# A change to a kernel

A Trainium2 kernel in raw Bass. Each change is traced through the code before it is run; then its result is given, and at the end why.

## The inputs

The reference program's inputs, by name, type and shape:

~~~text
x: float32 [16, 256, 256]
ctx_1024: float32 [16, 120, 256]
mask_Bx1xSxS2_ik1: int32 [16, 1, 256, 120]
L0_attn_pos_emb: float32 [2048, 256]
L0_attn_global_memory: float32 [1, 64, 256]
L0_attn_conv_w: float32 [256, 256, 4]
L0_attn_conv_b: float32 [256]
L0_attn_gate_w: float32 [512, 256]
L0_attn_gate_b: float32 [256]
L0_attn_out_w: float32 [256, 256]
L0_attn_out_b: float32 [256]
L0_xattn_Wq: float32 [256, 256]
L0_xattn_Wk: float32 [256, 256]
L0_xattn_Wv: float32 [256, 256]
L0_xattn_Wo: float32 [256, 256]
L0_ffn_router_w: float32 [8, 256]
L0_ffn_w1: float32 [8, 512, 256]
L0_ffn_w2: float32 [8, 256, 512]
L0_ffn_w3: float32 [8, 512, 256]
~~~

## The kernel

This version passes the check below. Parts that the changes do not touch are left out, as marked.

~~~python
from contextlib import ExitStack
import numpy as np
import concourse.bass as bass
from concourse import mybir
F32 = mybir.dt.float32
BF16 = mybir.dt.bfloat16
I32 = mybir.dt.int32
U32 = mybir.dt.uint32
ALU = mybir.AluOpType
ACT = mybir.ActivationFunctionType
AX_X = mybir.AxisListType.X
P = 128
D = 256
DT = D // P
H = 16
HD = D // H
HU = H // DT
NB = 16
S = 256
# ... lines 20 to 23 left out
KX = 120
E = 8
# ... lines 26 to 38 left out
Q_PARTS = (0, 0, 0, 1, 1, 2)
K_PARTS = (0, 1, 2, 0, 1, 0)
SLOTS = len(Q_PARTS)
KS = SLOTS * HD
KX_ROWS = KS + HU
class Memory:
    def __init__(self, nc, a, ctx):
# ... lines 46 to 48 left out
        self.neg_ident = self.sb("neg_ident", [P, P], BF16)
        self.eps = self.sb("eps", [P, 4])
        self.scores = [self.ps(f"ps_scores{i}", [P, HU, P]) for i in range(2)]
        self.turn = self.ps("ps_turn", [P, HU, P])
# ... lines 53 to 65 left out
        self.cross_in, self.q_made, self.q_read, self.q_stored, self.mask_in, self.zero_done = (
            self.sem(n) for n in ("cross_in", "q_made", "q_read", "q_stored", "mask_in", "zero_done"))
        self.q_stacked, self.k_stacked = ([self.sem(f"{n}{i}") for i in range(3)] for n in ("q_stacked", "k_stacked"))
# ... lines 69 to 71 left out
    def sb(self, name, shape, dt=F32, ctx=None):
        return (ctx or self.ctx).enter_context(self.nc.sbuf_tensor(name, shape, dt))
    def ps(self, name, shape):
        return self.ctx.enter_context(self.nc.psum_tensor(name, shape, F32))
    def sem(self, name):
        return self.ctx.enter_context(self.nc.semaphore(name))
# ... lines 78 to 87 left out
def self_attention(m, ctx):
    nc, a = m.nc, m.a
    sb = lambda n, s, dt=F32: m.sb(n, s, dt, ctx)
    sem = lambda n: m.sem("sa_" + n)
    UPR = 2 * DT * NT
    OPR = UPR // 2
    R = 2
    NP = NB // R
    GK = 3 * G
    pos = sb("pos", [P, NT, D])
    conv_w = m.taps
    conv_b = sb("conv_b", [P, D])
    gate_w = sb("gate_w", [P, 2 * DT, D])
    gate_b = sb("gate_b", [P, DT])
    out_w = sb("out_w", [P, DT, D])
    out_b = sb("out_b", [P, D])
    w = [sb(f"w{i}", [P, NT, D]) for i in range(4)]
    wT = sb("wT", [P, DT, R, S])
    wp = sb("wp", [P, 3, DT, R, S], BF16)
    rest = sb("rest", [P, DT, S])
    gn = sb("gn", [P, D])
# ... lines 109 to 111 left out
    qs, ks = ([first[:].rearrange("k (h r t) -> k h r t", h=H, r=R), sb(n, [k, H, R, S], BF16)[:]]
              for first, n, k in ((m.q_stack, "qs1", KX_ROWS), (m.k_stack, "ks1", KS)))
    gs = [sb(f"gs{i}", [KX_ROWS, H, GK], BF16) for i in range(2)]
    vl = [sb(f"vl{i}", [P, NT, H, 2 * HD]) for i in range(2)]
    vg = [sb(f"vg{i}", [P, H, 2 * HD]) for i in range(2)]
# ... lines 117 to 120 left out
    att = [[sb(f"att{n}{kind}", [P, D]) for kind in range(2)] for n in range(NT)]
    memory = att[1][1]
    attT = sb("attT", [P, 2 * DT, S])
    tanhT = sb("tanhT", [P, DT, S])
# ... lines 125 to 142 stand in the diff
        sem(n) for n in ("stepped", "mv_done", "rstd_done", "norm_done", "w_done"))
    wT_made, wT_read, w_first, w_split = (sem(n) for n in ("wT_made", "wT_read", "w_first", "w_split"))
    row0_stored, w_stored = sem("row0_stored"), sem("w_stored")
    row0_stacked, w_stacked, g_stacked = (
        [sem(f"{n}{i}") for i in range(3)] for n in ("row0_stacked", "w_stacked", "g_stacked"))
    vl_done, xb_done, vg_done = sem("vl_done"), sem("xb_done"), sem("vg_done")
    mem_made, mem_read, conv_made, conv_read, gT_made, gT_read = (
        sem(n) for n in ("mem_made", "mem_read", "conv_made", "conv_read", "gT_made", "gT_read"))
    g_first, g_split, g_stored = (sem(n) for n in ("g_first", "g_split", "g_stored"))
    scored, maxed, shifted, exped, valued, out_copied = (
        sem(n) for n in ("scored", "maxed", "shifted", "exped", "valued", "out_copied"))
    max_turned, max_copied = sem("max_turned"), sem("max_copied")
    back_made, back_read, att_made, att_read = (
        sem(n) for n in ("back_made", "back_read", "att_made", "att_read"))
    gate_made, diff_done, tanh_done, half_done, mixed, proj_made, proj_read = (
        sem(n) for n in ("gate_made", "diff_done", "tanh_done", "half_done", "mixed", "proj_made", "proj_read"))
    ctx_in = [sem("ctx_in0"), sem("ctx_in1")]
# ... lines 160 to 166 stand in the diff
    def global_unit(b, s):
        return UPR // 2 * b + s // 2
    def sync_program(sp):
        x_t = a["x"].rearrange("b (n p) d -> p (b n) d", p=P)
# ... lines 171 to 175 left out
        def stack(dst, scratch, parts, loaded, before, under_way, paced=True):
            for s, part in enumerate(parts):
                if paced and (s > 2 or under_way):
                    sp.wait_ge(loaded[s % 3], before + 16 * (s // 3))
                sp.dma_start(dst[s:KS:SLOTS], scratch[part].rearrange("(h d) t -> d h t", d=HD))\
                    .then_inc(loaded[s % 3], 16)
        def stack_first_pair(r, stored, stacked, paced):
            rows = w_scr[0][:, :, r * S:(r + 1) * S]
            sp.wait_ge(w_split, 3 * r + 3)
            sp.dma_start(rows.rearrange("c (k p) t -> p c k t", p=P), wp[:, :, :, r, :]).then_inc(stored, 16)
            sp.wait_ge(stored, 16)
            stack(qs[0][:, :, r, :], rows, Q_PARTS, stacked, 0, False, paced)
            if r > 0:
                stack(ks[0][:, :, r, :], rows, K_PARTS, stacked, 32, True, paced)
        def stack_w(p):
            i = p % 2
            sp.wait_ge(w_split, 3 * R * (p + 1))
# ... lines 193 to 197 left out
            if p > 1:
                sp.wait_ge(shifted, R * UPR * (p - 1))
            stack(qs[i].rearrange("k h r t -> k h (r t)"), w_scr[i], Q_PARTS, w_stacked, 64 * p, False)
            stack(ks[i].rearrange("k h r t -> k h (r t)"), w_scr[i], K_PARTS, w_stacked, 64 * p + 32, True)
        def stack_g(p):
            i = p % 2
            sp.wait_ge(g_split, 3 * p + 3)
            if p > 0:
                for loaded in g_stacked:
                    sp.wait_ge(loaded, 32 * p)
            sp.dma_start(g_scr[i].rearrange("c (k p) t -> p c k t", p=P), gp[:]).then_inc(g_stored, 16)
# ... lines 209 to 215 stand in the diff
            sp.dma_start(ctx_n[c % 2][:], a["ctx"][c]).then_inc(ctx_in[c % 2], 16)
        def store_keys_values(c):
            sp.wait_ge(k_split, 3 * c + 3)
            sp.dma_start(m.k_scr[:, :, c, :].rearrange("c (k p) t -> p c k t", p=P), kp[:]).then_inc(k_stored, 16)
# ... lines 220 to 229 left out
        def stack_cross_keys():
            sp.wait_ge(k_stored, 16 * R)
            sp.wait_ge(shifted, R * UPR * (NP - 1))
            for s, part in enumerate(K_PARTS):
                if s > 2:
                    sp.wait_ge(m.k_stacked[s % 3], 16)
                sp.dma_start(m.ks[0][s:KS:SLOTS].rearrange("k h r t -> k h (r t)"),
                             m.k_scr[part, :, 0:R, :].rearrange("(h d) r t -> d h (r t)", d=HD))\
                    .then_inc(m.k_stacked[s % 3], 16)
        def stack_cross_queries(r):
            sp.wait_ge(w_split, 3 * (NB + r) + 3)
            sp.dma_start(m.q_scr[r].rearrange("c (k p) t -> p c k t", p=P), wp[:, :, :, r, :]).then_inc(m.q_stored, 16)
            sp.wait_ge(m.q_stored, 16 * r + 16)
            stack(m.qs[r], m.q_scr[r], Q_PARTS, m.q_stacked, 32 * r, r > 0)
        sp.dma_start(m.xres[:, 0:NT, :], x_t[:, 0:NT, :]).then_inc(x_first, 16)
        sp.dma_start(pos[:], a["pos_emb"][0:S].rearrange("(n p) d -> p n d", p=P)).then_inc(first_in, 16)
        sp.dma_start(m.ident[:], a["ident"]).then_inc(first_in, 16)
# ... lines 247 to 263 stand in the diff
        for p in range(1, NP):
            if p < NP - 1:
                load_x(p + 1)
            stack_w(p)
# ... lines 268 to 284 left out
    def gpsimd_program(pool):
        def deviations(c):
# ... lines 287 to 292 left out
            pool.tensor_tensor(rstd[i][:], rstd[i][:], m.eps[:, 0:1].unsqueeze(1).broadcast_to((P, NT, 1)),
                               ALU.pow).then_inc(rstd_done, 1)
        def add_pos(c):
            pool.wait_ge(norm_done, NT * c + NT)
            pool.tensor_tensor(w[c % 4][:], w[c % 4][:], pos[:], ALU.add).then_inc(w_done, 1)
        def add_out_bias(c):
# ... lines 299 to 309 stand in the diff
            pool.wait_ge(w_split, 3 * c + 2)
            pool.tensor_tensor(wp[:, 2, :, r, :], rest[:], wp[:, 1, :, r, :], ALU.subtract).then_inc(w_split, 1)
        def values_of(c):
            i, g = c % 2, slice(0, G) if c % R == 0 else slice(G, P)
            pool.wait_ge(w_done, c + 1)
            if c > 1:
                pool.wait_ge(valued, UPR * (c - 1))
            pool.tensor_copy(vl[i][:, :, :, 0:HD], w[c % 4][:].rearrange("p n (h d) -> p n h d", d=HD))\
                .then_inc(vl_done, 1)
            pool.wait_ge(conv_read, c // R + 1)
            pool.wait_ge(vl_done, c + 1)
            pool.tensor_copy(vg[i][g, :, 0:HD], gn[g, :].rearrange("p (h d) -> p h d", d=HD)).then_inc(vg_done, 1)
            pool.wait_ge(vg_done, c + 1)
        def split_g(p):
            pool.wait_ge(g_first, p + 1)
            pool.tensor_tensor(grest[:], gT[:], gp[:, 0, :, :], ALU.subtract).then_inc(g_split, 1)
            pool.wait_ge(g_split, 3 * p + 1)
            pool.tensor_copy(gp[:, 1, :, :], grest[:]).then_inc(g_split, 1)
# ... lines 328 to 334 stand in the diff
            pool.wait_ge(k_split, 3 * c + 1)
            pool.tensor_copy(kp[:, 1, :, :], krest[:]).then_inc(k_split, 1)
            pool.wait_ge(k_split, 3 * c + 2)
            pool.tensor_tensor(kp[:, 2, :, :], krest[:], kp[:, 1, :, :], ALU.subtract).then_inc(k_split, 1)
# ... lines 339 to 351 left out
        pool.memset(rowmax[1][:], 0.0).then_inc(pool_set, 1)
# ... lines 353 to 355 left out
        pool.wait_ge(first_in, N_FIRST)
        split_w(1)
        pool.wait_ge(conv_in, N_CONV)
        pool.wait_ge(w_split, 6)
        pool.tensor_copy(vg[0][G:P, :, 0:HD], memory[G:P, :].rearrange("p (h d) -> p h d", d=HD)).then_inc(pool_set, 1)
        pool.wait_ge(pool_set, 9)
        pool.tensor_copy(vg[1][0:G, :, 0:HD], memory[0:G, :].rearrange("p (h d) -> p h d", d=HD)).then_inc(pool_set, 1)
        for i in range(2):
            pool.wait_ge(pool_set, 10 + i)
            pool.tensor_copy(gs[i][KS:, :, :].rearrange("j (f h) g -> j f h g", f=DT),
                             m.ident[KS:KX_ROWS, KS:KX_ROWS].unsqueeze(1).unsqueeze(3).broadcast_to((HU, DT, HU, GK)))\
                .then_inc(pool_set, 1)
# ... lines 368 to 375 stand in the diff
            add_out_bias(c)
        for b in range(NB + 1):
            ahead, nxt, even = b + 3 < NB, b // R + 1 < NP, b % R == 0
# ... lines 379 to 384 left out
            if b + 1 < NB:
                values_of(b + 1)
# ... lines 387 to 403 left out
    def tensor_program(pe):
# ... lines 405 to 434 left out
        def scores(b, s):
            n, kind, f = unit(s)
            p, r, U = b // R, b % R, UPR * b + s
            i = p % 2
            if s == 0 and b == 0:
                for loaded in row0_stacked:
# ... lines 441 to 446 left out
            for h in range(HU):
                mm = pe.matmul(m.scores[0][:, h, :], ks[i][:, f * HU + h, r, n * P:(n + 1) * P],
                               qs[i][0:KS, f * HU + h, r, n * P:(n + 1) * P], start=(h % 4 == 0), stop=False,
                               skip_group_check=True)
            mm.then_inc(scored, 1)
        def queries_scores(b, s):
            n, kind, f = unit(s)
            p, r, U = b // R, b % R, UPR * b + s
            i = p % 2
            if s == 1:
                for loaded in g_stacked:
                    pe.wait_ge(loaded, 32 * p + 32)
            if U > 1:
                pe.wait_ge(maxed, U - 1)
            for h in range(HU):
                mm = pe.matmul(m.turn[:, h, :], qs[i][0:KS, f * HU + h, r, n * P:(n + 1) * P],
                               gs[i][0:KS, f * HU + h, r * G:r * G + P], start=(h % 4 == 0), stop=(h % 4 == 3),
                               skip_group_check=True)
            mm.then_inc(scored, 1)
        def turn_max(b, s):
            U = UPR * b + s
            pe.wait_ge(maxed, U + 1)
            if U > 1:
# ... lines 470 to 477 stand in the diff
            i = p % 2
            pe.wait_ge(max_copied, global_unit(b, s) + 1)
            for h in range(HU):
                mm = pe.matmul(m.scores[1][:, h, :], gs[i][:, f * HU + h, r * G:r * G + P],
                               qs[i][:, f * HU + h, r, n * P:(n + 1) * P], start=(h % 4 == 0), stop=(h % 4 == 3),
                               skip_group_check=True)
            mm.then_inc(shifted, 1)
        def subtract_max(b, s):
            pe.wait_ge(maxed, UPR * b + s + 1)
            for h in range(HU):
                mm = pe.matmul(m.scores[0][:, h, :], rowmax[0][:, h:h + 1].broadcast_to((P, P)),
                               m.neg_ident[:], start=False, stop=(h % 4 == 3), skip_group_check=True)
            mm.then_inc(shifted, 1)
        def values(b, s):
            n, kind, f = unit(s)
            i, U = b % 2, UPR * b + s
            if s == 0:
                pe.wait_ge(vl_done, b + 1)
                pe.wait_ge(vg_done, b + 1)
            if U == 0:
                pe.wait_ge(k_read, 1)
                pe.wait_ge(v_read, 1)
            elif kind == 0:
                pe.wait_ge(out_copied, U // 2)
            pe.wait_ge(exped, U + 1)
            for h in range(HU):
                v = vg[i][:, f * HU + h, :] if kind else vl[i][:, n, f * HU + h, :]
                j = h % 4
                mm = pe.matmul(m.out[32 * j:32 * j + 32, 2 * kind + h // 4, :], v, probs[s % 2][:, h, :], start=True,
                               stop=True, tile_position=(0, 32 * j), skip_group_check=True)
            mm.then_inc(valued, 1)
        def turn_back(b, n, kind, bank):
            pe.wait_ge(out_copied, OPR * b + 2 * n + 2)
            for f in range(2):
                for g in range(2):
                    mm = pe.transpose(bank[:, (2 * f + g) * P:(2 * f + g + 1) * P], outT[2 * n + f][:, 2 * kind + g, :],
                                      m.ident[:])
            mm.then_inc(back_made, 1)
        def turn_att(b, n, bank):
            pe.wait_ge(back_read, OPR * b + 2 * n + 2)
            for kind in range(2):
                for k in range(DT):
                    c = (kind * DT + k) * P
# ... lines 521 to 526 stand in the diff
                    mm = pe.matmul(m.misc[:, o * S:(o + 1) * S], gate_w[:, c, o * P:(o + 1) * P], attT[:, c, :],
                                   start=(c == 0), stop=(c == 2 * DT - 1))
            mm.then_inc(gate_made, 1)
        def project(b):
            pe.wait_ge(mixed, b + 1)
            for n in range(NT):
                for k in range(DT):
                    mm = pe.matmul(m.misc[:, n * D:(n + 1) * D], mixT[:, k, n * P:(n + 1) * P], out_w[:, k, :],
                                   start=(k == 0), stop=(k == DT - 1))
            mm.then_inc(proj_made, 1)
        def turn_c(c, bank):
            pe.wait_ge(ctx_in[c % 2], 16 * (c // 2 + 1))
            for k in range(DT):
                mm = pe.transpose(bank[:, k * KX:(k + 1) * KX], ctx_n[c % 2][:, k * P:(k + 1) * P],
                                  m.ident[0:KX, 0:KX])
            mm.then_inc(cT_made, 1)
        def keys_values(c, bank):
            pe.wait_ge(cT_read, c + 1)
            for o in range(DT):
                for k in range(DT):
                    pe.matmul(bank[:, o * KX:(o + 1) * KX], wk[:, k, o * P:(o + 1) * P], cT[:, k, :],
                              start=(k == 0), stop=(k == DT - 1))
            for k in range(DT):
                mm = pe.matmul(bank[0:KX, DT * KX:DT * KX + D], cT[:, k, :], wv[:, k, :], start=(k == 0),
# ... lines 551 to 553 left out
        pe.wait_ge(first_in, N_FIRST)
        turn_w(0, m.misc)
        turn_w(1, side[1])
        pe.wait_ge(conv_in, N_CONV)
        for k in range(DT):
            mm = pe.transpose(side[0][:, k * G:(k + 1) * G], memory[0:G, k * P:(k + 1) * P], m.ident[0:G, 0:G])
# ... lines 560 to 563 left out
        pe.wait_ge(rest_in, N_REST)
        keys_values(0, whole_out)
        pe.wait_ge(dve_set, 1)
        scores(0, 0)
        for b in range(NB + 1):
            p = b // R
            some, more, old, even, nxt = b < NB, b < NB - 1, b > 0, b % R == 0, b // R + 1 < NP
            last = b // R == NP - 1
            if some:
# ... lines 573 to 582 stand in the diff
                else:
                    pe.wait_ge(gT_read, 1)
                turn_c(b + 1, m.misc)
            if old:
                values(b - 1, UPR - 1)
# ... lines 588 to 593 stand in the diff
                    turn_w(b + 2, m.misc)
                else:
                    turn_g(p + 1)
            elif last:
                pe.wait_ge(proj_read, b - 1)
                cross_queries(1)
# ... lines 600 to 608 stand in the diff
                queries_scores(b, 3)
                subtract_max(b, 2)
            if old:
                if (nxt or last) and even:
# ... lines 613 to 619 left out
                turn_back(b - 1, 1, 1, m.misc)
            if some:
                values(b, 1)
            if some:
                scores(b, 4)
# ... lines 625 to 637 stand in the diff
                    pe.wait_ge(v_read, b + 2)
                if (nxt or last) and even:
                    pe.wait_ge(wT_read, b + 4)
                queries_scores(b, 5)
                subtract_max(b, 4)
            if old:
                gate(b - 1)
            if some:
                values(b, 3)
            if some:
                scores(b, 6)
                turn_max(b, 5)
                turn_back(b, 0, 0, side[0])
                values(b, 4)
                keys_scores(b, 5)
# ... lines 653 to 659 left out
            if some:
                pe.wait_ge(back_read, OPR * b + 1)
                queries_scores(b, 7)
                subtract_max(b, 6)
# ... lines 664 to 669 left out
                turn_back(b, 0, 1, m.misc)
                values(b, 5)
            if more:
                scores(b + 1, 0)
            if some:
                turn_max(b, 7)
                values(b, 6)
# ... lines 677 to 681 left out
    def scalar_program(act):
        def copy_wT(c, bank):
            act.wait_ge(wT_made, c + 1)
            if c > 1:
                act.wait_ge(w_split, 3 * (c - 2) + 1)
                act.wait_ge(conv_made, c // R)
            act.copy(wT[:, :, c % R, :], bank.rearrange("p (k t) -> p k t", k=DT)).then_inc(wT_read, 1)
        def first_w(c):
# ... lines 690 to 693 left out
            if p == 1:
                act.wait_ge(row0_stored, 16)
# ... lines 696 to 703 left out
        def copy_gT(p):
# ... lines 705 to 710 left out
            if p > 0:
                act.wait_ge(g_stored, 16 * p)
            act.copy(gp[:, 0, :, :], gT[:]).then_inc(g_first, 1)
        def copy_cT(c, bank):
# ... lines 715 to 717 left out
            act.copy(cT[:], bank[:, 0:DT * KX].rearrange("p (k t) -> p k t", k=DT)).then_inc(cT_read, 1)
        def copy_keys_values(c, bank):
            act.wait_ge(kv_made, c + 1)
            if c > 0:
                act.wait_ge(k_split, 3 * c)
            act.copy(kT[:], bank[:, 0:DT * KX].rearrange("p (k t) -> p k t", k=DT)).then_inc(k_read, 1)
            if c > 1:
# ... lines 725 to 730 stand in the diff
            act.copy(kp[:, 0, :, :], kT[:]).then_inc(k_first, 1)
        whole_out = m.out[:].rearrange("p a b -> p (a b)")
        def exponentials(b, s):
            U = UPR * b + s
            act.wait_ge(shifted, U + 1)
            if U > 1:
                act.wait_ge(valued, U - 1)
            act.activation(probs[s % 2][:], m.scores[s % 2][:], ACT.Exp, scale=SCALE).then_inc(exped, 1)
        def copy_max(b, s):
            n, kind, f = unit(s)
            act.wait_ge(max_turned, global_unit(b, s) + 1)
            act.copy(qs[b // R % 2][KS:, f * HU:(f + 1) * HU, b % R, n * P:(n + 1) * P],
                     m.scores[1][KS:KX_ROWS, 0:1, :].broadcast_to((HU, HU, P))).then_inc(max_copied, 1)
        def copy_out(b, s):
            n, kind, f = unit(s)
            act.wait_ge(valued, UPR * b + s + 1)
# ... lines 747 to 754 left out
        def squash(b):
            act.wait_ge(gate_made, b + 1)
            if b > 0:
                act.wait_ge(half_done, b)
            for o in range(DT):
                act.activation(tanhT[:, o, :], m.misc[:, o * S:(o + 1) * S], ACT.Tanh, bias=gate_b[:, o:o + 1],
                               scale=0.5).then_inc(tanh_done, 1)
# ... lines 762 to 771 stand in the diff
        first_w(1)
        act.wait_ge(mem_made, 1)
        act.copy(gT[:, :, G:2 * G], side[0][:, 0:DT * G].rearrange("p (k g) -> p k g", k=DT)).then_inc(mem_read, 1)
        act.wait_ge(mem_read, 1)
        act.wait_ge(row0_stored, 16)
        for s, part in enumerate(K_PARTS):
            act.dma_start(ks[0][s:KS:SLOTS, :, 0, :], w_scr[0][part, :, 0:S].rearrange("(h d) t -> d h t", d=HD))\
                .then_inc(row0_stacked[s % 3], 16)
        copy_cT(0, whole_out)
# ... lines 781 to 792 stand in the diff
                copy_out(b - 1, 7)
            if some:
                copy_max(b, 1)
            if nxt and even:
# ... lines 797 to 805 left out
            if some:
                exponentials(b, 1)
            if some:
                exponentials(b, 2)
                copy_out(b, 1)
            if some:
# ... lines 812 to 823 stand in the diff
                first_w(b + 3)
            if old:
                squash(b - 1)
            if some:
                copy_out(b, 3)
            if some:
                copy_max(b, 5)
                exponentials(b, 5)
# ... lines 832 to 834 left out
            if some:
                exponentials(b, 6)
                copy_out(b, 5)
            if some:
                copy_max(b, 7)
                copy_attT(b, 0, side[0])
                exponentials(b, 7)
    def vector_program(dve):
        steps = 0
        def step(ins):
            nonlocal steps
# ... lines 846 to 848 left out
        def normalise(c):
            i = c % 2
            if c == 0:
                dve.wait_ge(x_first, 16)
            elif c < NB:
                dve.wait_ge(x_in[c // R % 2], 16 * (c // R // 2 + 1))
            else:
                dve.wait_ge(proj_read, c - NB + 1)
            for n in range(NT):
                ins = dve.bn_stats(stats[i][:, n, :], m.xres[:, NT * (c % NB) + n, :])
            step(ins)
            for n in range(NT):
                dve.bn_aggr(mv[i][:, n, :], stats[i][:, n, :]).then_inc(mv_done, 1)
        def apply_norm(c):
            dve.wait_ge(rstd_done, 2 * c + 2)
            if c > 3:
                dve.wait_ge(wT_made, c - 3)
                dve.wait_ge(vl_done, c - 3)
            for n in range(NT):
                dve.tensor_scalar(w[c % 4][:, n, :], m.xres[:, NT * (c % NB) + n, :], mv[c % 2][:, n, 0:1],
                                  rstd[c % 2][:, n, :], ALU.subtract, ALU.mult).then_inc(norm_done, 1)
        def add_conv_bias(p):
# ... lines 871 to 874 left out
            dve.tensor_tensor(gn[:], m.misc[:, 0:D], conv_b[:], ALU.add).then_inc(conv_read, 1)
        def maxima(b, s):
            n, kind, f = unit(s)
            U = UPR * b + s
# ... lines 879 to 885 stand in the diff
            sums = bank.rearrange("p (h d) -> p h d", h=H)
            dve.wait_ge(back_made, o + 1)
            if o > 1:
                dve.wait_ge(back_read, o - 1)
            step(dve.reciprocal(rec[kind][:], sums[:, :, HD:HD + 1]))
            if b > 0:
                dve.wait_ge(att_made, NT * (b - 1) + n + 1)
            dve.tensor_tensor(att[n][kind][:].rearrange("p (h d) -> p h d", d=HD), sums[:, :, 0:HD],
                              rec[kind][:].broadcast_to((P, H, HD)), ALU.mult).then_inc(back_read, 1)
# ... lines 895 to 908 left out
        for c in range(2):
            normalise(c)
        for c in range(2):
            apply_norm(c)
            dve.wait_ge(norm_done, NT * c + NT)
            dve.wait_ge(first_in, N_FIRST)
            dve.tensor_tensor(w[c][:], w[c][:], pos[:], ALU.add).then_inc(w_done, 1)
        dve.wait_ge(w_first, 1)
        dve.tensor_tensor(rest[:], wT[:, :, 0, :], wp[:, 0, :, 0, :], ALU.subtract).then_inc(w_split, 1)
        dve.wait_ge(w_split, 1)
        dve.tensor_copy(wp[:, 1, :, 0, :], rest[:]).then_inc(w_split, 1)
# ... lines 920 to 926 stand in the diff
        dve.tensor_tensor(grest[:], gT[:], gp[:, 0, :, :], ALU.subtract).then_inc(g_split, 1)
        dve.wait_ge(g_split, 1)
        dve.tensor_copy(gp[:, 1, :, :], grest[:]).then_inc(g_split, 1)
# ... lines 930 to 941 stand in the diff
                maxima(b, 2)
            if old:
                divide(b - 1, 1, 0, side[1])
            if ahead:
                apply_norm(b + 3)
            if some:
# ... lines 948 to 950 left out
            if some:
                maxima(b, 4)
            if some:
                maxima(b, 5)
            if some:
                maxima(b, 6)
                divide(b, 0, 0, side[0])
# ... lines 958 to 961 left out
            if some:
# ... lines 963 to 974 left out
def cross_and_experts(m, ctx):
    nc, a = m.nc, m.a
    sb = lambda n, s, dt=F32: m.sb(n, s, dt, ctx)
    sem = lambda n: m.sem("xa_" + n)
    UPR = DT * NT
# ... lines 980 to 988 left out
    rest = sb("xrest", [P, DT, S])
# ... lines 990 to 998 left out
    rowmax = [sb(f"xa_rowmax{i}", [P, HU], BF16) for i in range(2)]
# ... lines 1000 to 1004 left out
    before, ones = sb("before", [P, P], BF16), sb("ones", [P, P], BF16)
# ... lines 1006 to 1024 left out
        sb(n, [P, E]) for n in ("room", "tiles_e", "taken", "behind", "skipped"))
# ... lines 1026 to 1063 left out
    pool_set = sem("pool_set")
    stepped, mv_done, rstd_done, norm_done = (sem(n) for n in ("stepped", "mv_done", "rstd_done", "norm_done"))
    nT_made, nT_read, q_first, q_split = (sem(n) for n in ("nT_made", "nT_read", "q_first", "q_split"))
    v_in = [sem(f"v_in{i}") for i in range(3)]
    scored, masked, maxed, shifted, exped, turned, valued, out_copied = (
        sem(n) for n in ("scored", "masked", "maxed", "shifted", "exped", "turned", "valued", "out_copied"))
    turn_read = sem("turn_read")
    back_made, back_read, att_made, att_read, proj_made, proj_read = (
        sem(n) for n in ("back_made", "back_read", "att_made", "att_read", "proj_made", "proj_read"))
    bmv_done, brstd_done, b_done = (sem(n) for n in ("bmv_done", "brstd_done", "b_done"))
    bT_made, bT_read, logits_made, logits_read = (
        sem(n) for n in ("bT_made", "bT_read", "logits_made", "logits_read"))
    x_stored, b_stored = ([sem(f"{n}{i}") for i in range(2)] for n in ("x_stored", "b_stored"))
    spares_stored = sem("spares_stored")
    tables_set, chosen, counted, counts_read, slotted = (
        sem(n) for n in ("tables_set", "chosen", "counted", "counts_read", "slotted"))
    BATCHES = NB // R
    T = R * NT
    route_in, dispatched, listed, records_in, records_turned, records_read = (
        sem(n) for n in ("route_in", "dispatched", "listed", "records_in", "records_turned", "records_read"))
    within_done, lanes_counted, far_done, slots_done = (
        sem(n) for n in ("within_done", "lanes_counted", "far_done", "slots_done"))
    w2_in = sem("w2_in")
    w13_in, tile_in = ([sem(f"{n}{i}") for i in range(k)] for n, k in (("w13_in", 3), ("tile_in", 4)))
    x_turned, xT_read, h_made, silu_done, gate_done, y_made, y_scaled, y_added = (
        sem(n) for n in ("x_turned", "xT_read", "h_made", "silu_done", "gate_done", "y_made", "y_scaled", "y_added"))
    def sync_program(sp):
# ... lines 1091 to 1131 left out
        def stack(dst, parts, part_rows, loaded, before, half):
            for i in range(3):
                if half:
                    sp.wait_ge(loaded[i], before + 16)
                s = 3 * half + i
                sp.dma_start(dst[s:KS:SLOTS], part_rows(parts[s])).then_inc(loaded[i], 16)
# ... lines 1138 to 1142 left out
        def stack_q(b, half):
            i = b % 2
            if half == 0:
                sp.wait_ge(q_stored, 16 * b + 16)
                sp.wait_ge(scored, UPR * (b - 1))
            stack(qs[i], Q_PARTS, lambda part: q_scr[i][part].rearrange("(h d) t -> d h t", d=HD), q_stacked, 32 * b, half)
        def stack_k(p, half):
            if half == 0:
                for loaded in k_stacked:
                    sp.wait_ge(loaded, 32 * p)
                if p > 1:
                    sp.wait_ge(scored, R * UPR * (p - 1))
            rows = lambda part: m.k_scr[part, :, R * p:R * p + R, :].rearrange("(h d) r t -> d h (r t)", d=HD)
            stack(ks[p % 2].rearrange("k h r t -> k h (r t)"), K_PARTS, rows, k_stacked, 32 * p, half)
        def load_v(b):
            if b > 2:
                sp.wait_ge(valued, UPR * (b - 2))
# ... lines 1160 to 1202 left out
    def gpsimd_program(pool):
# ... lines 1204 to 1228 left out
        def set_tables():
# ... lines 1230 to 1234 left out
            for j in range(TOP):
                pool.tensor_copy(entry[:, :, j, 0:1], token1[:].unsqueeze(2)).then_inc(tables_set, 1)
# ... lines 1237 to 1282 left out
        def make_zero(b):
            pool.wait_ge(mask_in, 16 * b + 16)
            pool.wait_ge(masked, UPR * (b - 1))
            pool.tensor_scalar(zero[b % 2], mask[b % 2], 0.0, None, ALU.is_equal).then_inc(zero_done, 1)
        def split_row(b):
# ... lines 1288 to 1291 left out
            pool.tensor_tensor(rest[:], qT[:], qp[:, 0, :, :], ALU.subtract).then_inc(q_split, 1)
            pool.wait_ge(q_split, 3 * c + 1)
            pool.tensor_copy(qp[:, 1, :, :], rest[:]).then_inc(q_split, 1)
            pool.wait_ge(q_split, 3 * c + 2)
            pool.tensor_tensor(qp[:, 2, :, :], rest[:], qp[:, 1, :, :], ALU.subtract).then_inc(q_split, 1)
# ... lines 1297 to 1342 left out
    def tensor_program(pe):
# ... lines 1344 to 1359 left out
        def scores(b, s):
# ... lines 1361 to 1373 left out
        def subtract_max(b, s):
            pe.wait_ge(maxed, UPR * b + s + 1)
            for g in range(2):
                mm = pe.matmul(m.scores[s % 2][:, 4 * g:4 * g + 4, 0:KX], m.neg_ident[:],
                               rowmax[s % 2][:, 4 * g:4 * g + 4].unsqueeze(2).broadcast_to((P, 4, KX)),
                               start=False, stop=True, skip_group_check=True)
            mm.then_inc(shifted, 1)
        def turn(b, s):
# ... lines 1382 to 1390 left out
        def values(b, s):
            f, U = s % DT, UPR * b + s
            if s == 0:
                pe.wait_ge(v_in[b % 3], 16 * (b // 3) + 16)
            pe.wait_ge(turn_read, U + 1)
            if f == 0 and U > 0:
                pe.wait_ge(out_copied, U // 2)
            for h in range(HU):
                j = h % 4
                mm = pe.matmul(m.out[32 * j:32 * j + 32, 2 * f + h // 4, :], vx[b % 3][:, f * HU + h, :],
                               probsT[s % 2][0:KX, h, :], start=True, stop=True, tile_position=(0, 32 * j),
                               skip_group_check=True)
            mm.then_inc(valued, 1)
        def turn_back(b, n):
            pe.wait_ge(out_copied, NT * b + n + 1)
            for g in range(4):
                mm = pe.transpose(m.misc[:, g * P:(g + 1) * P], outT[n][:, g, :], m.ident[:])
            mm.then_inc(back_made, 1)
# ... lines 1409 to 1418 left out
        def turn_row(r):
            pe.wait_ge(b_done, NT * r + NT)
            pe.wait_ge(turn_read, min(UPR * (r + 2) + 1, UPR * NB))
# ... lines 1422 to 1427 left out
        def logits(r):
# ... lines 1429 to 1433 left out
            if r < NB - 2:
                pe.wait_ge(exped, UPR * (r + 2) + 3)
                place = m.scores[0][:, 0:NT, KX:KX + E]
            else:
                pe.wait_ge(proj_read, NT * NB)
                pe.wait_ge(counts_read, BATCHES - 1)
                place = late_logits[r % 2]
# ... lines 1441 to 1445 left out
        def count(k):
# ... lines 1447 to 1451 left out
            if k < BATCHES - 2:
                pe.wait_ge(exped, UPR * (R * k + 4) + 3)
# ... lines 1454 to 1461 left out
            for t in range(T):
                mm = pe.matmul(space(0, 1), ones[:], sel[:, t:t + 1, :], start=(t == 0), stop=(t == T - 1),
                               skip_group_check=True)
# ... lines 1465 to 1477 left out
        def count_within():
            pe.wait_ge(within_done, 1)
            for e in range(E):
                mm = pe.matmul(within_ps[:, e:e + 1], within[e], ones[:, 0:1], start=True, stop=True,
                               skip_group_check=True)
            mm.then_inc(lanes_counted, 1)
        def turn_x(r):
            if r == 0:
                pe.wait_ge(turn_read, UPR * NB)
# ... lines 1487 to 1492 left out
        def hidden(r):
            pe.wait_ge(xT_read, r + 1)
            pe.wait_ge(w13_in[r % 3], 32 * (r // 3) + 32)
            if r < 2:
                pe.wait_ge(exped, UPR * NB)
# ... lines 1498 to 1637 left out
    def scalar_program(act):
        def apply_norm(b):
            c = b - R
            act.wait_ge(rstd_done, 4 * c + 4)
            if c > 0:
                act.wait_ge(nT_made, c)
            for n in range(NT):
                act.activation(xn[:, n, :], m.xres[:, NT * b + n, :], ACT.Identity, bias=shift[:, n, :],
                               scale=rstd[:, n, :]).then_inc(norm_done, 1)
# ... lines 1647 to 1666 left out
        def exponentials(b, s):
            U = UPR * b + s
            act.wait_ge(shifted, U + 1)
            if U > 1:
                act.wait_ge(turned, U - 1)
            act.activation(probs[s % 2][:, :, 0:KX], m.scores[s % 2][:, :, 0:KX], ACT.Exp, scale=SCALE)\
                .then_inc(exped, 1)
        def evacuate(b, s):
# ... lines 1675 to 1678 left out
            act.copy(probsT[s % 2][0:KX, :, :], m.turn[0:KX, :, :]).then_inc(turn_read, 1)
# ... lines 1680 to 1686 left out
        def copy_attT(b, n):
            act.wait_ge(att_made, NT * b + n + 1)
            act.copy(attT[:], m.misc[:, 0:D].rearrange("p (k t) -> p k t", k=DT)).then_inc(att_read, 1)
# ... lines 1690 to 1762 left out
    def vector_program(dve):
# ... lines 1764 to 1769 left out
        def normalise(b):
            c = b - R
            if c > 0:
                dve.wait_ge(norm_done, NT * c)
            for n in range(NT):
                ins = dve.bn_stats(stats[:, n, :], m.xres[:, NT * b + n, :])
            step(ins)
            for n in range(NT):
                dve.bn_aggr(mv[:, n, :], stats[:, n, :]).then_inc(mv_done, 1)
        def copy_logits(r):
            place = m.scores[0][:, 0:NT, KX:KX + E] if r < NB - 2 else late_logits[r % 2]
            dve.wait_ge(logits_made, r + 1)
            dve.tensor_copy(logit[:, NT * r:NT * r + NT, :], place).then_inc(logits_read, 1)
        def copy_counts(k):
            place = m.scores[0][:, 3:4 + T, KX:KX + E] if k < BATCHES - 2 else late_counts
# ... lines 1785 to 1787 left out
            dve.tensor_copy(counts[:], place).then_inc(counts_read, 1)
# ... lines 1789 to 1809 left out
        def place(k):
# ... lines 1811 to 1918 left out
        def maxima(b, s):
# ... lines 1920 to 1928 left out
            dve.copy_predicated(sc, zero[b % 2][:, n, :].unsqueeze(1).broadcast_to((P, HU, KX)),
                                masked_score[:].unsqueeze(2).broadcast_to((P, HU, KX))).then_inc(masked, 1)
            dve.wait_ge(masked, U + 1)
            dve.tensor_reduce(rowmax[s % 2][:], sc, AX_X, ALU.max).then_inc(maxed, 1)
        def divide(b, n):
# ... lines 1934 to 1939 left out
            dve.tensor_tensor(att[:].rearrange("p (h d) -> p h d", d=HD), sums[:, :, 0:HD],
                              rec[:].broadcast_to((P, H, HD)), ALU.mult).then_inc(back_read, 1)
        def residual(b, n):
# ... lines 1943 to 1945 left out
            dve.tensor_tensor(x, m.misc[:, 0:D], x, ALU.add).then_inc(proj_read, 1)
# ... lines 1947 to 2059 left out
~~~

## The check

Each version is built for the chip and then run in the instruction-level simulator with its race detector on. The run must end, and the outputs must be finite and agree with the reference within bounds. A version can fail by a data race, a semaphore race, a deadlock, NaN or inf, wrong values, a read of memory that it has not written, or a refusal by the build. The simulator fills memory that was never written with NaN and refuses most reads of bytes that still belong to an earlier tile.

## Change 1, to the kernel above

~~~diff
--- before.py
+++ after.py
@@ -125,18 +125,19 @@
     diffT = sb("diffT", [P, DT, S])
     mixT = diffT
     probs = [sb(f"sa_probs{i}", [P, HU, P]) for i in range(2)]
-    rowmax = [sb(f"sa_rowmax{i}", [P, n], BF16) for i, n in enumerate((HU, 32))]
+    rowmax = [sb(f"sa_rowmax{i}", [P, n], BF16) for i, n in enumerate((HU, KX_ROWS))]
     outT = [sb(f"sa_outT{i}", [P, 4, P]) for i in range(4)]
     wk, wv = (sb(n + "_sb", [P, DT, D]) for n in ("WkT", "WvT"))
     ctx_n = [sb(f"ctx_n{i}", [KX, D]) for i in range(2)]
     cT = sb("cT", [P, DT, KX])
     kT = sb("kT", [P, DT, KX])
     kp = sb("kp", [P, 3, DT, KX], BF16)
-    krest = sb("krest", [P, DT, KX])
+    krest = rest[:, :, 0:KX]
     vx = [sb(f"sa_vx{i}", [KX, H, 2 * HD]) for i in range(2)]
     w_scr = [nc.dram_tensor(f"w_scr{i}", [3, D, R * S], BF16, kind="Internal").ap() for i in range(2)]
     g_scr = [nc.dram_tensor(f"g_scr{i}", [3, D, GK], BF16, kind="Internal").ap() for i in range(2)]
-    x_first, first_in, conv_in, rest_in = sem("x_first"), sem("first_in"), sem("conv_in"), sem("rest_in")
+    x_first, first_in, conv_in, rest_in, late_in = (
+        sem(n) for n in ("x_first", "first_in", "conv_in", "rest_in", "late_in"))
     x_in = [sem("x_in0"), sem("x_in1")]
     pool_set, dve_set, bias_set, warm = sem("pool_set"), sem("dve_set"), sem("bias_set"), sem("warm")
     stepped, mv_done, rstd_done, norm_done, w_done = (
@@ -160,7 +161,7 @@
     cT_made, cT_read, kv_made, k_read, k_first, v_read, k_split, k_stored = (
         sem(n) for n in ("cT_made", "cT_read", "kv_made", "k_read", "k_first", "v_read", "k_split", "k_stored"))
     v_stored = [sem("v_stored0"), sem("v_stored1")]
-    N_FIRST, N_CONV, N_REST = 2 * 16, 4 * 16, 7 * 16
+    N_FIRST, N_CONV, N_REST, N_LATE_IN = 2 * 16, 4 * 16, 5 * 16, 2 * 16
     side = [m.half[i].rearrange("p a b -> p (a b)") for i in range(2)]
     def unit(s):
         return s // 4, s % 2, s // 2 % 2
@@ -209,7 +210,10 @@
             sp.wait_ge(g_stored, 16 * p + 16)
             if p > 1:
                 sp.wait_ge(shifted, R * UPR * (p - 1))
-            stack(gs[i][:], g_scr[i], K_PARTS, g_stacked, 32 * p, False)
+            if p > 0:
+                stack(gs[i], g_scr[i], K_PARTS, g_stacked, 32 * p, False)
+            else:
+                stack(gs[i], g_scr[i], K_PARTS[0:3], g_stacked, 0, False)
         def load_ctx(c):
             if c > 1:
                 sp.wait_ge(cT_made, c - 1)
@@ -247,17 +251,17 @@
         sp.dma_start(m.xres[:, NT:2 * NT, :], x_t[:, NT:2 * NT, :]).then_inc(x_in[0], 16)
         sp.wait_ge(x_in[0], 16)
         load_ctx(0)
+        for k in range(DT):
+            sp.dma_start(gate_b[:, k:k + 1], a["gate_b"][k * P:(k + 1) * P].unsqueeze(1)).then_inc(rest_in, 16)
+        sp.dma_start(out_b[:], a["out_b"].unsqueeze(0).broadcast_to((P, D))).then_inc(rest_in, 16)
         sp.dma_start(wk[:], a["WkT"].rearrange("(k p) o -> p k o", p=P)).then_inc(rest_in, 16)
         sp.dma_start(wv[:], a["WvT"].rearrange("(k p) o -> p k o", p=P)).then_inc(rest_in, 16)
+        stack_first_pair(0, row0_stored, row0_stacked, False)
         load_x(1)
         load_ctx(1)
-        for k in range(DT):
-            sp.dma_start(gate_b[:, k:k + 1], a["gate_b"][k * P:(k + 1) * P].unsqueeze(1)).then_inc(rest_in, 16)
-        sp.dma_start(gate_w[:], a["gate_w"].rearrange("(k p) o -> p k o", p=P)).then_inc(rest_in, 16)
-        sp.dma_start(out_w[:], a["out_w"].rearrange("(k p) o -> p k o", p=P)).then_inc(rest_in, 16)
-        sp.dma_start(out_b[:], a["out_b"].unsqueeze(0).broadcast_to((P, D))).then_inc(rest_in, 16)
-        stack_first_pair(0, row0_stored, row0_stacked, False)
         stack_g(0)
+        sp.dma_start(gate_w[:], a["gate_w"].rearrange("(k p) o -> p k o", p=P)).then_inc(late_in, 16)
+        sp.dma_start(out_w[:], a["out_w"].rearrange("(k p) o -> p k o", p=P)).then_inc(late_in, 16)
         stack_first_pair(1, w_stored, w_stacked, True)
         store_keys_values(0)
         load_ctx(2)
@@ -299,11 +303,16 @@
             x = m.xres[:, NT * c:NT * c + NT, :]
             pool.wait_ge(norm_done, NT * c + NT)
             pool.tensor_tensor(x, x, out_b[:].unsqueeze(1).broadcast_to((P, NT, D)), ALU.add).then_inc(xb_done, 1)
+        rows_split = keys_split = 0
         def split_w(c):
             r = c % R
             pool.wait_ge(w_first, c + 1)
+            nonlocal rows_split
+            if keys_split > 0:
+                pool.wait_ge(k_split, 3 * keys_split)
             if c > 0:
                 pool.wait_ge(w_split, 3 * c)
+            rows_split = c + 1
             pool.tensor_tensor(rest[:], wT[:, :, r, :], wp[:, 0, :, r, :], ALU.subtract).then_inc(w_split, 1)
             pool.wait_ge(w_split, 3 * c + 1)
             pool.tensor_copy(wp[:, 1, :, r, :], rest[:]).then_inc(w_split, 1)
@@ -328,7 +337,10 @@
             pool.wait_ge(g_split, 3 * p + 2)
             pool.tensor_tensor(gp[:, 2, :, :], grest[:], gp[:, 1, :, :], ALU.subtract).then_inc(g_split, 1)
         def split_k(c):
+            nonlocal keys_split
             pool.wait_ge(k_first, c + 1)
+            pool.wait_ge(w_split, 3 * rows_split)
+            keys_split = c + 1
             if c > 0:
                 pool.wait_ge(k_split, 3 * c)
             pool.tensor_tensor(krest[:], kT[:], kp[:, 0, :, :], ALU.subtract).then_inc(k_split, 1)
@@ -368,8 +380,8 @@
         pool.wait_ge(pool_set, 12)
         pool.wait_ge(rest_in, N_REST)
         pool.tensor_scalar(gate_b[:], gate_b[:], 0.5, None, ALU.mult).then_inc(bias_set, 1)
+        values_of(0)
         deviations(2)
-        values_of(0)
         split_k(0)
         add_pos(2)
         for c in range(3):
@@ -470,8 +482,8 @@
                 pe.wait_ge(exped, U - 1)
             else:
                 pe.wait_ge(pool_set, 12)
-            pe.matmul(m.scores[1][KS:, 0, :], rowmax[1][:], m.neg_ident[:], start=True, stop=True,
-                      tile_position=(0, KS), skip_group_check=True).then_inc(max_turned, 1)
+            pe.matmul(m.scores[1][0:KX_ROWS, 0, :], rowmax[1][:], m.neg_ident[:], start=True, stop=True,
+                      skip_group_check=True).then_inc(max_turned, 1)
         def keys_scores(b, s):
             n, kind, f = unit(s)
             p, r = b // R, b % R
@@ -521,6 +533,8 @@
                     mm = pe.transpose(bank[:, c:c + P], att[n][kind][:, k * P:(k + 1) * P], m.ident[:])
             mm.then_inc(att_made, 1)
         def gate(b):
+            if b == 0:
+                pe.wait_ge(late_in, N_LATE_IN)
             pe.wait_ge(att_read, NT * b + NT)
             for o in range(DT):
                 for c in range(2 * DT):
@@ -573,10 +587,12 @@
                 if old:
                     pe.wait_ge(att_read, NT * (b - 1) + 1)
                 else:
+                    subtract_max(b, 0)
                     pe.wait_ge(mem_read, 1)
                     pe.wait_ge(wT_read, 2)
                 queries_scores(b, 1)
-                subtract_max(b, 0)
+                if old:
+                    subtract_max(b, 0)
             if more:
                 if old:
                     pe.wait_ge(proj_read, b - 1)
@@ -588,6 +604,10 @@
             if some:
                 scores(b, 2)
                 turn_max(b, 1)
+            if old:
+                if not some:
+                    pe.wait_ge(maxed, UPR * b)
+                turn_back(b - 1, 1, 0, side[1])
             if nxt or last and even:
                 pe.wait_ge(cT_read, b + 2)
                 if even:
@@ -600,9 +620,6 @@
             if some:
                 values(b, 0)
                 keys_scores(b, 1)
-                pe.wait_ge(maxed, UPR * b + 2)
-            if old:
-                turn_back(b - 1, 1, 0, side[1])
             if some:
                 if old:
                     pe.wait_ge(back_read, OPR * (b - 1) + 3)
@@ -625,13 +642,13 @@
                 turn_max(b, 3)
             if old:
                 turn_att(b - 1, 1, m.misc)
-            if some:
-                values(b, 2)
-                keys_scores(b, 3)
             if (nxt or last) and even:
                 turn_w(b + 3, side[1])
             if more:
                 keys_values(b + 1, side[0])
+            if some:
+                values(b, 2)
+                keys_scores(b, 3)
             if some:
                 if more:
                     pe.wait_ge(k_read, b + 2)
@@ -725,6 +742,7 @@
                 act.wait_ge(v_stored[c % 2], 16 * (c // 2))
             act.copy(vx[c % 2][:, :, 0:HD], bank[0:KX, DT * KX:DT * KX + D].rearrange("p (h d) -> p h d", d=HD))\
                 .then_inc(v_read, 1)
+        def first_k(c):
             act.wait_ge(k_read, c + 1)
             if c > 0:
                 act.wait_ge(k_stored, 16 * c)
@@ -762,10 +780,10 @@
         act.wait_ge(pool_set, 1)
         act.activation(m.eps[:, 1:2], m.eps[:, 0:1], ACT.Exp).then_inc(warm, 1)
         act.wait_ge(x_first, 16)
-        act.dma_start(conv_w[:], a["conv_w"].rearrange("(k p) t o -> p k t o", p=P)).then_inc(conv_in, 16)
         act.dma_start(conv_b[:], a["conv_b"].unsqueeze(0).broadcast_to((P, D))).then_inc(conv_in, 16)
         act.dma_start(memory[0:G, :], a["global_memory"][0]).then_inc(conv_in, 16)
         act.dma_start(memory[G:P, :], a["global_memory"][0]).then_inc(conv_in, 16)
+        act.dma_start(conv_w[:], a["conv_w"].rearrange("(k p) t o -> p k t o", p=P)).then_inc(conv_in, 16)
         copy_wT(0, m.misc[:])
         first_w(0)
         copy_wT(1, side[1])
@@ -781,12 +799,18 @@
         copy_gT(0)
         act.wait_ge(pool_set, 8)
         copy_keys_values(0, whole_out)
+        first_k(0)
         act.wait_ge(bias_set, 1)
         for b in range(NB + 1):
             some, old, even, nxt = b < NB, b > 0, b % R == 0, b // R + 1 < NP
             last = b // R == NP - 1
             if some:
                 exponentials(b, 0)
+            if b == 0:
+                act.wait_ge(g_stored, 16)
+                for s in range(3, SLOTS):
+                    act.dma_start(gs[0][s:KS:SLOTS], g_scr[0][K_PARTS[s]].rearrange("(h d) t -> d h t", d=HD))\
+                        .then_inc(g_stacked[s % 3], 16)
             if b + 1 < NB:
                 copy_cT(b + 1, m.misc)
             if old:
@@ -812,12 +836,14 @@
                 copy_max(b, 3)
             if old:
                 copy_attT(b - 1, 1, m.misc[:])
-            if some:
-                exponentials(b, 3)
             if (nxt or last) and even:
                 copy_wT(b + 3, side[1])
             if b + 1 < NB:
                 copy_keys_values(b + 1, side[0])
+            if some:
+                exponentials(b, 3)
+            if b + 1 < NB:
+                first_k(b + 1)
             if some:
                 exponentials(b, 4)
             if nxt and even:
@@ -879,7 +905,8 @@
             dve.wait_ge(scored, U + 1)
             if U > 1:
                 dve.wait_ge(shifted, U - 1)
-            dve.tensor_reduce(rowmax[kind][:, 0:HU], m.turn[:] if kind else m.scores[0][:], AX_X, ALU.max)\
+            place = rowmax[1][:, KS:KX_ROWS] if kind else rowmax[0][:]
+            dve.tensor_reduce(place, m.turn[:] if kind else m.scores[0][:], AX_X, ALU.max)\
                 .then_inc(maxed, 1)
         def divide(b, n, kind, bank):
             o = OPR * b + 2 * n + kind
@@ -920,7 +947,6 @@
         dve.wait_ge(w_split, 2)
         dve.tensor_tensor(wp[:, 2, :, 0, :], rest[:], wp[:, 1, :, 0, :], ALU.subtract).then_inc(w_split, 1)
         dve.tensor_scalar(m.neg_ident[:], m.ident[:], -1.0, None, ALU.mult).then_inc(dve_set, 1)
-        normalise(2)
         dve.wait_ge(conv_in, N_CONV)
         add_conv_bias(0)
         dve.wait_ge(g_first, 1)
@@ -930,12 +956,14 @@
         dve.wait_ge(g_split, 2)
         dve.tensor_tensor(gp[:, 2, :, :], grest[:], gp[:, 1, :, :], ALU.subtract).then_inc(g_split, 1)
         maxima(0, 0)
-        apply_norm(2)
+        normalise(2)
         for b in range(NB + 1):
             some, more, old, even = b < NB, b < NB - 1, b > 0, b % R == 0
             ahead, nxt = b + 3 < NB + R, b // R + 1 < NP
             if some:
                 maxima(b, 1)
+            if b == 0:
+                apply_norm(2)
             if ahead:
                 normalise(b + 3)
             if some:
~~~

### Trace

1. The diff in order.
- `rowmax[1]` grows from 32 to `KX_ROWS` columns.
- `krest` becomes a view of `rest`.
- A semaphore `late_in` is added; `N_REST` drops to 5*16 and `N_LATE_IN` is 2*16.
- `stack_g(0)` loads three parts on SP; ACT issues the other three.
- SP start-up is reordered.
- Pool: `split_w` and `split_k` gain counters and waits; `values_of(0)` precedes `deviations(2)`.
- `turn_max` writes `m.scores[1][0:KX_ROWS, 0, :]` without a tile position.
- `gate` waits on `late_in`.
- PE: `subtract_max(0, 0)` comes first; `turn_back(b-1, 1, 0)` moves up and one `maxed` wait goes; `turn_w` and `keys_values` precede `values(b, 2)`.
- ACT: `first_k` is split off, the `conv_w` load goes last, and the copies precede `exponentials(b, 3)`.
- DVE: `maxima` writes columns KS on; `normalise(2)` and `apply_norm(2)` come later.

2. Shapes of the widened maximum. HD = 16 and SLOTS = 6, so KS = 96, HU = 8, KX_ROWS = 104. The stationary operand is [128, 104] bf16 and the moving one [128, 128], so the output is 104 partitions by 128 fp32 inside one bank. Column 96+h of `rowmax[1]` lands on partition 96+h, and `copy_max` reads `[KS:KX_ROWS, 0:1, :]`: the right rows. Columns 0:96 come from `pool.memset(rowmax[1][:], 0.0)`, and PE waits `pool_set` 12 at the first use. DVE never touches those columns, so they stay zero.

3. Does the wider write hit live scores? It now overwrites partitions 0 to 95 of head 0 in `m.scores[1]` and clears the written-bits of four quadrants there. The earlier reader is `exponentials` of unit U-2. The retained wait is `exped >= U - 1`, which counts units 0 to U-2. For U = 3 that is 2, so unit 1 has been read. `keys_scores` then restarts with `start=(h % 4 == 0)` after `max_copied`. No live score or open group is lost.

4. DVE against the memset at the first trip. `maxima(0, 1)` waits `scored` 2, hence `queries_scores(0, 1)`, which waits every `g_stacked` at 32. Half of each count comes from ACT DMAs issued after `act.wait_ge(pool_set, 8)`. The `pool_set` wait for 9 after the first `vg` copy places eight increments before that copy, this memset's among them. The write is ordered. Later, `shifted >= U - 1` holds the overwrite until `turn_max` of U-2 has been read.

5. `g_stacked`. SP adds 16 to each of three semaphores for s = 0, 1, 2; ACT adds 16 to each for s = 3, 4, 5 after `g_stored` 16. No wait asks for 16; PE and `stack_g(1)` ask for 32. The Trainium skill's DMA page warns that two DMAs sharing a semaphore make an intermediate count meaningless; only the full sum is used here. The rows s::6 are disjoint, and `gs[0][KS:]` is Pool's. For p = 1 the base is 32 and the paced wait for s = 3 is 48, after both halves were awaited.

6. Can that placement hang? ACT reaches the DMAs after `exponentials(0, 0)`, which needs `shifted` 1. PE now issues `subtract_max(0, 0)` before the `g_stacked` waits, and DVE runs `maxima(0, 0)` before it. `g_stored` needs `g_split` 3, made by DVE before `maxima(0, 0)`. In the old PE order this would have been a cycle; the moved call breaks it.

7. Loads. `rest_in` receives gate_b twice, out_b, wk and wv: five, equal to `N_REST`. `late_in` receives gate_w and out_w: two. The first reader is `gate(0)`, which waits 32; `project(0)` follows on PE. `stack_first_pair(0)` waits `w_split` 3, which rows 0 and 1 alone feed, so placing it ahead of `load_x(1)` is harmless. `conv_in` still totals four.

8. Aliased `krest`. 120 columns fit in 256. `split_k(0)` waits `w_split` 3*2 = 6, covering DVE's row 0 and Pool's row 1. A following `split_w(2)` waits `k_split` 3 and `w_split` 6. In a middle trip each function waits for the last issue of the other, always earlier in Pool's program, so no self-deadlock arises. The final subtraction of each, which reads `rest`, carries the third increment. Both counters are initialised before the functions are called, and `nonlocal` precedes the assignment.

9. Removed `maxed` wait. What is `side[1]`? It comes from `m.half[1]`, whose definition is left out. The visible PSUM tiles suggest that it shares `m.turn`: scores 4 banks, turn 2, out and misc one each. If so, `turn_back(b-1, 1, 0, side[1])` must follow `maxima(b, 1)`. It now sits after `turn_max(b, 1)`, which waits `maxed >= 8b + 2`, the very value removed. At b = 16 it waits 128, and units 0 to 127 supply it. Its `out_copied` 4b needs `values(b-1, 7)`, issued earlier, and ACT's `copy_out(b-1, 7)`, which precedes `copy_max(b, 1)`. `queries_scores(b, 3)` still waits `back_read`.

10. `turn_w(b+3, side[1])` and `keys_values(b+1, side[0])` move ahead. `turn_max(b, 3)` has waited `maxed` 8b+4, so the turn banks have been read. `wT_read`, `k_read` and `v_read` are still awaited before `queries_scores(b, 5)`.

11. Does the move create a cycle? While b+3 < NB, `turn_w(b+3)` needs Pool's `add_pos(b+3)`, and part of Pool's loop is left out. `apply_norm(b+3)` precedes DVE's later maxima. If Pool ran `split_k(b+1)` first, it would wait `k_first`, which in the passing ACT order already stood behind `copy_wT(b+3)`; that order would have hung before. The visible `values_of(b+1)` needs only `valued` 8b. On ACT, `copy_keys_values(b+1)` now precedes `exponentials(b, 3)`, and it needs `k_split` 3(b+1) and an older `v_stored`; no printed SP wait ties these to unit 3 of row b. `first_k` stays behind `exponentials(b, 3)`, as before. PE and ACT moved the same way.

12. `first_k` writes `kp[:, 0]` after `k_read` and `k_stored`; the old splits are done, since the preceding copy waited `k_split`. Pool still waits `k_first`.

13. Start-up on DVE and Pool. `values_of(0)` needs `conv_read` 1, made before `maxima(0, 0)`. `normalise(2)` follows that, then `deviations(2)`. DVE passes `maxima(0, 1)`, which needs only `bias_set` from Pool, given before `values_of(0)`. `apply_norm(2)` then finds `rstd_done` 6. `normalise(3)` still comes after 2, so the cumulative counts keep their order.

14. Weighing. No printed line yields a fault. The riskiest access is the transpose into `side[1]`, closed by `pe.wait_ge(maxed, U + 1)` in `turn_max`; next is the wide write to `scores[1]`, closed by `exped`. The residual risk is a cycle through the unseen SP or Pool order. The forecast is a pass.

Verdict before the run: it passes the check (chance of passing: 86 in 100).

### Result

The version passed the check. It also gave the right result on a Trainium2 chip.

## Why change 1 passed

A near version deadlocked:

~~~text
DeadlockException: Deadlock detected!
simulate(): machine quiescent with 17 timeline(s) still parked — deadlock:
  core 0 I-116: parked on SemWait { wait: SyncWait { sync_type: semaphore, id: 131, ant_name: Some("sa_w_split"), wait_mode: sem_ge_imm, wait_value: Some(12), wait_reg: None }, receive_overhead_ns: 0 }
  core 0 I-1261: parked on SemWait { wait: SyncWait { sync_type: semaphore, id: 140, ant_name: Some("sa_g_stacked0"), wait_mode: sem_ge_imm, wait_value: Some(32), wait_reg: None }, receive_overhead_ns: 12 }
[cut]
~~~

From that version to this one:

~~~diff
--- before.py
+++ after.py
@@ -588,8 +588,10 @@
                     pe.wait_ge(att_read, NT * (b - 1) + 1)
                 else:
+                    subtract_max(b, 0)
                     pe.wait_ge(mem_read, 1)
                     pe.wait_ge(wT_read, 2)
                 queries_scores(b, 1)
-                subtract_max(b, 0)
+                if old:
+                    subtract_max(b, 0)
             if more:
                 if old:
~~~

The new place most exposed is the split load of `gs[0]`. SP loads slots 0 to 2, and ACT issues slots 3 to 5 in its loop, after `exponentials(b, 0)`. That activation waits `shifted` 1, which only `subtract_max(0, 0)` gives. `queries_scores(0, 1)` waits `pe.wait_ge(loaded, 32 * p + 32)`, and 16 of each 32 comes from ACT's loads.

In this version `subtract_max(b, 0)` stands in the `else` branch ahead of `queries_scores(b, 1)`. Its own input, `maxed` 1, comes from `maxima(0, 0)`, which DVE runs before its loop. So ACT proceeds, issues the three DMAs, and the counts reach 32.

The near version kept `subtract_max(b, 0)` after `queries_scores(b, 1)` for b = 0 as well. PE then waited for ACT's half of `g_stacked`, while ACT waited for PE's `shifted`. The message shows I-1261 parked on `sa_g_stacked0` for 32, most likely PE's wait. I-116, parked on `sa_w_split` for 12, is likely SP's `3 * R * (p + 1)` in `stack_w(1)`, stuck downstream. The rule comes from the code's program order and waits; the message confirms the semaphore and value.

The trace in hindsight. The forecast was right, and step 6 decided it: it named the cycle of the old PE order and the moved call that breaks it. Step 7's "which rows 0 and 1 alone feed" is false: `w_split` 3 comes from row 0 alone, since `split_w(1)` first waits 3. Step 11's "needs only `valued` 8b" is false: `values_of(b + 1)` also waits `w_done` b+2 and `conv_read`. Step 13's "needs only `bias_set` from Pool" is false: ACT also waits `pool_set` 8 before it. None changes the outcome. Step 9 guessed the banks of `m.half`, and step 11 rested on Pool and SP lines left out; the pass settles the doubt about a cycle on the simulated schedule, and the chip run gave the right result.

To carry over. When part of a load moves to another engine's queue, list what that engine waits for before issuing it, and check that those of these signals that depend on the consumer of the load do not stand behind its own wait on the load.
